# Second staging buffer for the combine weights of the last batch, with one completion semaphore per buffer

A Trainium2 kernel in raw Bass, reviewed for correctness before it was run.

## The reference

~~~python
import numpy as np
import jax
import jax.numpy as jnp
def _softmax(x, axis=-1):
    return jax.nn.softmax(x, axis=axis)
def _gelu(x):
    return jax.nn.gelu(x, approximate=True)
def _silu(x):
    return jax.nn.silu(x)
def _sigmoid(x):
    return jax.nn.sigmoid(x)
def _layernorm(x, axis=-1, eps=1e-05):
    m = jnp.mean(x, axis=axis, keepdims=True)
    v = jnp.var(x, axis=axis, keepdims=True)
    return (x - m) / jnp.sqrt(v + eps)
def _scatter_add(tgt, idx, src, axis=0):
    return tgt.at[idx].add(src)
def _segment_sum(src, seg, n):
    return jax.ops.segment_sum(src, seg, n)
kernel_name = 'mk_perceiver_d1_seqx_r2_f1a7f1'
def setup_inputs(seed: int=0):
    np.random.seed(seed)
    _w = jnp.asarray
    def _rec_inputs():
        import jax
        import jax.numpy as jnp
        _rk = jax.random.key(seed)
        x = -0.0003929 + 0.9999 * jax.random.normal(jax.random.fold_in(_rk, 1), (2, 512, 512), jnp.float32)
        _lenS = 512 - jax.random.randint(jax.random.fold_in(_rk, 7), (2,), 0, max(1, 512 // 4) + 1, jnp.int32)
        _lenS2 = 8192 - jax.random.randint(jax.random.fold_in(_rk, 8), (2,), 0, max(1, 8192 // 4) + 1, jnp.int32)
        _ctx_1024P = jax.random.normal(jax.random.fold_in(_rk, 11), (2, 16, 512), jnp.float32)
        _ctx_1024c = jax.random.dirichlet(jax.random.fold_in(_rk, 511), 0.3 * jnp.ones((16,), jnp.float32), (2, 8192))
        _ctx_1024t = jnp.einsum('bsk,bkd->bsd', _ctx_1024c, _ctx_1024P)
        _ctx_1024t = _ctx_1024t * jax.lax.rsqrt(jnp.mean(jnp.square(_ctx_1024t)) + 1e-12) * 0.953939
        ctx_1024 = 2.81802e-05 + 1.00001 * (_ctx_1024t + 0.3 * jax.random.normal(jax.random.fold_in(_rk, 611), (2, 8192, 512), jnp.float32))
        return (x, ctx_1024, _lenS2)
    x, ctx_1024, _lenS2 = _rec_inputs()
    def _L0_xattn_setup():
        import jax, jax.numpy as jnp
        import numpy as np
        NEG = -10000000000000.0
        key = jax.random.key(seed)
        ks = jax.random.split(key, 7)
        B, L, D, E = (8, 1024, 512, 512)
        Q = jax.random.normal(ks[0], (B, L, D), dtype=jnp.float32)
        K = jax.random.normal(ks[1], (B, L, D), dtype=jnp.float32)
        V = jax.random.normal(ks[2], (B, L, D), dtype=jnp.float32)
        query_pad_idxs = jax.random.randint(ks[3], (B,), 0, L)
        key_pad_idxs = jax.random.randint(ks[4], (B,), 0, L)
        W = jax.random.normal(ks[5], (E, D), dtype=jnp.float32) / np.sqrt(D)
        b = jax.random.normal(ks[6], (E,), dtype=jnp.float32) * 0.01
        return {'Q': Q, 'K': K, 'V': V, 'query_pad_idxs': query_pad_idxs, 'key_pad_idxs': key_pad_idxs, 'W': W, 'b': b}
    _L0_xattn_all = _L0_xattn_setup()
    _L0_xattn_in = {k: v for k, v in _L0_xattn_all.items() if k in ('W', 'b')}
    del _L0_xattn_all
    def _L0_attn_setup():
        import jax, jax.numpy as jnp
        import numpy as np
        import math
        N_HEAD = 16
        HEAD_QKV = 512
        WM_DECAY_LENGTH = 1024
        WM_DECAY_RATE = 1.0
        WM_ECHOIC = 16
        def decay_weight_matrix(n):
            dl = WM_DECAY_LENGTH - WM_ECHOIC + 1
            nums = jnp.linspace(0.0, 1.0, dl)
            decay_values = 1.0 - jnp.power(nums, 1.0 / (np.e * WM_DECAY_RATE))
            decay_values = jnp.concatenate([jnp.ones(WM_ECHOIC - 1), decay_values])
            decay_values = decay_values[:n]
            idx = jnp.arange(n)[:, None] - jnp.arange(n)[None, :]
            mat = decay_values[jnp.clip(idx, 0, n - 1)]
            return jnp.tril(mat).astype(jnp.float32)
        key = jax.random.key(seed)
        k1, k2, k3 = jax.random.split(key, 3)
        B, T, C = (2, 1024, 512)
        x = jax.random.normal(k1, (B, T, C), dtype=jnp.float32)
        W_attn = jax.random.normal(k2, (C, 3 * HEAD_QKV), dtype=jnp.float32) * (1.0 / math.sqrt(C))
        W_proj = jax.random.normal(k3, (HEAD_QKV, C), dtype=jnp.float32) * (1.0 / math.sqrt(HEAD_QKV))
        return {'x': x, 'W_attn': W_attn, 'W_proj': W_proj}
    _L0_attn_all = _L0_attn_setup()
    _L0_attn_in = {k: v for k, v in _L0_attn_all.items() if k in ('W_attn', 'W_proj')}
    del _L0_attn_all
    def _L0_ffn_setup():
        import jax, jax.numpy as jnp
        import numpy as np
        B, SEQ, DIM = (2, 2048, 512)
        E, S = (8, 256)
        HID = 4 * DIM
        SCALE = DIM ** 0.5
        def rmsnorm(x, gamma):
            n = jnp.linalg.norm(x, axis=-1, keepdims=True)
            return x / jnp.maximum(n, 1e-12) * SCALE * gamma
        key = jax.random.key(seed)
        ks = jax.random.split(key, 4)
        w_init = lambda k, shape: jax.random.normal(k, shape, dtype=jnp.float32) * 0.02
        return {'x': jax.random.normal(ks[0], (B, SEQ, DIM), dtype=jnp.float32), 'norm_gamma': jnp.ones((DIM,), jnp.float32), 'slot_norm_gamma': jnp.ones((DIM,), jnp.float32), 'slot_embeds': jax.random.normal(ks[1], (E, S, DIM), dtype=jnp.float32), 'w1': w_init(ks[2], (E, DIM, HID)), 'b1': jnp.zeros((E, HID), jnp.float32), 'w2': w_init(ks[3], (E, HID, DIM)), 'b2': jnp.zeros((E, DIM), jnp.float32)}
    _L0_ffn_all = _L0_ffn_setup()
    _L0_ffn_in = {k: v for k, v in _L0_ffn_all.items() if k in ('norm_gamma', 'slot_norm_gamma', 'slot_embeds', 'w1', 'b1', 'w2', 'b2')}
    del _L0_ffn_all
    return {'x': x, 'ctx_1024': ctx_1024, '_lenS2': _lenS2, 'L0_xattn_W': _L0_xattn_in['W'], 'L0_xattn_b': _L0_xattn_in['b'], 'L0_attn_W_attn': _L0_attn_in['W_attn'], 'L0_attn_W_proj': _L0_attn_in['W_proj'], 'L0_ffn_norm_gamma': _L0_ffn_in['norm_gamma'], 'L0_ffn_slot_norm_gamma': _L0_ffn_in['slot_norm_gamma'], 'L0_ffn_slot_embeds': _L0_ffn_in['slot_embeds'], 'L0_ffn_w1': _L0_ffn_in['w1'], 'L0_ffn_b1': _L0_ffn_in['b1'], 'L0_ffn_w2': _L0_ffn_in['w2'], 'L0_ffn_b2': _L0_ffn_in['b2']}
def reference(x, ctx_1024, _lenS2, L0_xattn_W, L0_xattn_b, L0_attn_W_attn, L0_attn_W_proj, L0_ffn_norm_gamma, L0_ffn_slot_norm_gamma, L0_ffn_slot_embeds, L0_ffn_w1, L0_ffn_b1, L0_ffn_w2, L0_ffn_b2):
    import jax
    import jax.numpy as jnp
    def _L0_xattn_ref(Q, K, V, query_pad_idxs, key_pad_idxs, W, b):
        import jax, jax.numpy as jnp
        import numpy as np
        NEG = -10000000000000.0
        B, Lq, D = Q.shape
        Lk = K.shape[1]
        scale = 1.0 / jnp.sqrt(jnp.asarray(D, dtype=Q.dtype))
        scores = jnp.einsum('bqd,bkd->bqk', Q, K) * scale
        qpos = jnp.arange(Lq)[None, :, None]
        kpos = jnp.arange(Lk)[None, None, :]
        mask = (qpos >= query_pad_idxs[:, None, None]) & (kpos >= key_pad_idxs[:, None, None])
        scores = jnp.where(mask, jnp.asarray(NEG, scores.dtype), scores)
        attn = jax.nn.softmax(scores, axis=2)
        out = jnp.einsum('bqk,bkd->bqd', attn, V)
        return out @ W.T + b
    def _L0_attn_ref(x, W_attn, W_proj):
        import jax, jax.numpy as jnp
        import numpy as np
        import math
        N_HEAD = 16
        HEAD_QKV = 512
        WM_DECAY_LENGTH = 1024
        WM_DECAY_RATE = 1.0
        WM_ECHOIC = 16
        def decay_weight_matrix(n):
            dl = WM_DECAY_LENGTH - WM_ECHOIC + 1
            nums = jnp.linspace(0.0, 1.0, dl)
            decay_values = 1.0 - jnp.power(nums, 1.0 / (np.e * WM_DECAY_RATE))
            decay_values = jnp.concatenate([jnp.ones(WM_ECHOIC - 1), decay_values])
            decay_values = decay_values[:n]
            idx = jnp.arange(n)[:, None] - jnp.arange(n)[None, :]
            mat = decay_values[jnp.clip(idx, 0, n - 1)]
            return jnp.tril(mat).astype(jnp.float32)
        B, T, C = x.shape
        hd = HEAD_QKV // N_HEAD
        qkv = x @ W_attn
        q, k, v = jnp.split(qkv, 3, axis=-1)
        q = q.reshape(B, T, N_HEAD, hd).transpose(0, 2, 1, 3)
        k = k.reshape(B, T, N_HEAD, hd).transpose(0, 2, 1, 3)
        v = v.reshape(B, T, N_HEAD, hd).transpose(0, 2, 1, 3)
        att = jnp.einsum('bhqd,bhkd->bhqk', q, k) * (1.0 / math.sqrt(hd))
        causal = jnp.tril(jnp.ones((T, T), dtype=bool))
        att = jnp.where(causal, att, -jnp.inf)
        att = jax.nn.softmax(att, axis=-1)
        att = att * decay_weight_matrix(T)
        y = jnp.einsum('bhqk,bhkd->bhqd', att, v)
        y = y.transpose(0, 2, 1, 3).reshape(B, T, HEAD_QKV)
        return y @ W_proj
    def _L0_ffn_ref(x, norm_gamma, slot_norm_gamma, slot_embeds, w1, b1, w2, b2):
        import jax, jax.numpy as jnp
        import numpy as np
        B, SEQ, DIM = (2, 2048, 512)
        E, S = (8, 256)
        HID = 4 * DIM
        SCALE = DIM ** 0.5
        def rmsnorm(x, gamma):
            n = jnp.linalg.norm(x, axis=-1, keepdims=True)
            return x / jnp.maximum(n, 1e-12) * SCALE * gamma
        xn = rmsnorm(x, norm_gamma)
        sn = rmsnorm(slot_embeds, slot_norm_gamma)
        logits = jnp.einsum('bnd,esd->bnes', xn, sn)
        dispatch = jax.nn.softmax(logits, axis=1)
        b, n, e, s = logits.shape
        combine = jax.nn.softmax(logits.reshape(b, n, e * s), axis=-1)
        slots = jnp.einsum('bnd,bnes->besd', xn, dispatch)
        h = jnp.einsum('besd,edh->besh', slots, w1) + b1[None, :, None, :]
        h = jax.nn.gelu(h, approximate=False)
        eo = jnp.einsum('besh,ehd->besd', h, w2) + b2[None, :, None, :]
        eo = eo.reshape(b, e * s, DIM)
        out = jnp.einsum('bmd,bnm->bnd', eo, combine)
        return out
    x = x + _L0_xattn_ref(_layernorm(x, axis=-1), ctx_1024, ctx_1024, _lenS2, _lenS2, L0_xattn_W, L0_xattn_b)
    x = x + _L0_attn_ref(_layernorm(x, axis=-1), L0_attn_W_attn, L0_attn_W_proj)
    x = x + _L0_ffn_ref(_layernorm(x, axis=-1), L0_ffn_norm_gamma, L0_ffn_slot_norm_gamma, L0_ffn_slot_embeds, L0_ffn_w1, L0_ffn_b1, L0_ffn_w2, L0_ffn_b2)
    return x
_drawn_inputs = setup_inputs
def setup_inputs(seed=0):
    import zlib
    import numpy as np
    out = dict(_drawn_inputs(seed))
    spreads = {'L0_ffn_norm_gamma': (1.0, 0.2),
     'L0_ffn_slot_norm_gamma': (1.0, 0.2),
     'L0_ffn_b1': (0.0, 0.1),
     'L0_ffn_b2': (0.0, 0.1)}
    factors = {'L0_xattn_b': 5.706}
    for name, (base, spread) in spreads.items():
        noise = np.random.default_rng([zlib.crc32(name.encode()), seed]).standard_normal(out[name].shape)
        drawn = base * np.exp(spread * noise) if base else spread * noise
        out[name] = jnp.asarray(drawn.astype(out[name].dtype))
    for name, factor in factors.items():
        out[name] = (out[name] * factor).astype(out[name].dtype)
    return out
~~~

## The kernel before

This version passed the check below.

Parts that the change does not touch are left out, as marked.

~~~python
from contextlib import ExitStack
import concourse.bass as bass
from concourse import mybir
ALU = mybir.AluOpType
ACT = mybir.ActivationFunctionType
AX = mybir.AxisListType
F32 = mybir.dt.float32
F16 = mybir.dt.float16
BF16 = mybir.dt.bfloat16
I32 = mybir.dt.int32
P = 128
D = 512
DC = D // P
B = 2
NQ = 512
QT = NQ // P
T = B * QT
NK = 8192
KT = NK // P
CT = 4
KC = KT // CT
H = 16
HD = D // H
E = 8
ES = 256
M = E * ES
HID = 2048
HC = HID // 512
MC = M // 512
UP = 32.0
DOWN = 1.0 / (UP * UP)
EXP_UP = 7.0
NEG = -1e13
EPS = 1e-5
MASKED = -1e30
C_ID = 0
C_ONE = C_ID + P
C_SET = C_ONE + P
C_QPOS = C_SET
C_KPOS = C_QPOS + NQ
C_DECAY = C_SET
C_CAUSAL = C_DECAY + QT * P
C_END = C_CAUSAL + P
C_BLOCKS = C_END
C_ALL = C_BLOCKS + 6 * P
BLOCK_AT = {0: 0, 1: 4 * P, 3: 7 * P, 2: 8 * P}
N_CTX = B * 2 * KC
N_WO, N_WQ, N_WK, N_WV, N_WP = range(N_CTX, N_CTX + 5)
N_EXP = N_CTX + 5
GROUPS = B * MC
COMBINED = [[], []] + [[c] for c in range(MC)] + [[c, c + 1] for c in range(MC, GROUPS, 2)]
SMALL = 8
def products_after(n):
    if isinstance(n, int) and n >= N_CTX:
        if n < N_EXP:
            return 4 * N_CTX + SMALL * (n + 1 - N_CTX)
        return 4 * N_CTX + SMALL * 5 + 4 * (n + 1 - N_EXP)
    return 4 * n + 4
def program(nc, x, ctx_stream, square_stream, expert_stream, lens, xattn_b, gamma, slot_gamma,
            slot_embeds, b1, b2, consts, out):
    with ExitStack() as ctx:
        def sb(name, shape, dt):
            return ctx.enter_context(nc.sbuf_tensor(name, shape, dt))
        def sem(name):
            return ctx.enter_context(nc.semaphore(name))
        def dram(name, shape, dt):
            return nc.dram_tensor(name, shape, dt, kind="Internal").ap()
        psum = ctx.enter_context(nc.psum_tensor("psum", [P, 8, 512], F32))
        S = sb("S", [P, KT, 512], F32)
        A = sb("A", [P, 16, 512], F32)
        raw = sb("raw", [P, 2, CT * 512], F32)
        whi = sb("whi", [P, 2, CT, 512], F16)
        wlo = sb("wlo", [P, 2, CT, 512], F16)
        cst = sb("cst", [P, C_END], F32)
        run_max = sb("run_max", [P, 512], F32)
# ... lines 76 to 87 left out
        causal16 = sb("causal16", [P, P], BF16)
        one16 = sb("one16", [P, 2], F16)
        bn6 = sb("bn6", [P, T, 6], F32)
        mean_var = sb("mean_var", [P, T, 2], F32)
# ... lines 92 to 100 left out
        row_max = sb("row_max", [P, QT], F32)
        row_part = sb("row_part", [P, MC, QT], F32)
        row_bias = sb("row_bias", [P, B, QT], F32)
        row_sum = sb("row_sum", [P, B, QT, MC], F32)
        row_rec = sb("row_rec", [P, T], F32)
        sq_sum = sb("sq_sum", [P, T + M // P], F32)
# ... lines 107 to 110 left out
        decay = cst[:, C_DECAY:C_DECAY + QT * P]
        def view(buf, at, n, dt, *dims):
            v = buf[:, at:at + n, :].rearrange("p a b -> p (a b)")
            if dt != F32:
                v = v.bitcast(dt)
            names = "abc"[:len(dims)]
            if len(dims) > 1:
                v = v.rearrange(f"p ({' '.join(names)}) -> p {' '.join(names)}", **dict(zip(names, dims)))
            return v
        def flat(v):
            return v.rearrange("p a n -> p (a n)")
        NH = B * H
        qT = [view(A, 4 * i, 4, F16, DC, T * P) for i in range(2)]
        pp = [[view(A, 8 + 4 * u + 2 * i, 2, F16, CT, 512) for i in range(2)] for u in range(2)]
        x_nat = [view(S, 16, 4, F32, QT, 512), view(A, 12, 4, F32, QT, 512)]
        resid = view(S, 0, 8, F32, T, 512)
        tT = [view(S, 8 + 4 * i, 4, F16, DC, T * P) for i in range(2)]
        nat = view(S, 16, 8, F32, T, 512)
        q_stack = view(S, 24, 16, F16, B, H, NQ)
        k_stack = view(S, 40, 16, F16, B, H, NQ)
        o_nat = view(S, 56, 8, F32, T, 512)
        v_nat = [view(S, 56 + 4 * i, 4, F16, NH, QT, HD) for i in range(2)]
        y_nat = view(S, 16, 8, F32, QT, NH, HD)
        qk = [[view(A, 8 * w + 4 * i, 4, F16, B, DC, NQ) for i in range(2)] for w in range(2)]
        a_flat = flat(A[:, :, :])
        NB = QT * (QT + 1) // 2 * P
        prob = [a_flat[:, u * NB:(u + 1) * NB] for u in range(2)]
        prob_t = [a_flat[:, (2 + u) * NB:(3 + u) * NB] for u in range(2)]
        prob_16 = [[a_flat[:, (4 + u) * NB:(5 + u) * NB].bitcast(F16)[:, i * NB:(i + 1) * NB]
                    for i in range(2)] for u in range(2)]
        xn_nat = [view(S, 24 + 4 * i, 4, F16, T, 512) for i in range(2)]
        snT = [view(S, 48 + 8 * i, 8, F16, DC, M) for i in range(2)]
        L = view(S, 32, 16, F32, MC, QT, 512)
        se_nat = [view(S, at, 8, F32, M // P // 2, 512) for at in (24, 40)]
        disp = view(A, 0, 4, F32, QT, 512)
        disp_16 = [[view(A, 4 + 4 * u + 2 * i, 2, F16, QT, 512) for i in range(2)] for u in range(2)]
        comb = view(A, 12, 4, F32, QT, 512)
        slots = view(S, 16, 4, F32, DC, 512)
        slots_16 = view(S, 20, 4, F16, 2, DC, 512)
        comb_16 = [whi[:, 0, :, :], wlo[:, 0, :, :]]
        e_slots = [view(S, 8 + 4 * u, 4, F16, 2, DC, 512) for u in range(2)]
        e_comb = [view(S, 16 + 4 * u, 4, F16, 2, 4, 512) for u in range(2)]
        hid = view(S, 24, 4, F32, CT, 512)
        hid_16 = [[view(S, 28 + 4 * u + 2 * i, 2, F16, CT, 512) for i in range(2)] for u in range(2)]
        eo = view(S, 56, 4, F32, 4, 512)
        eo_16 = [view(S, 44 + 2 * i, 2, F16, 4, 512) for i in range(2)]
        b2_rows = view(S, 48, 8, F32, E, 512)
        b1_cols = run_max[:, 0:E * HID // P]
        o_scratch = dram("o_scratch", [P, QT * 512], F32)
        slots_dram = dram("slots_dram", [E, P, 2, DC, B, ES], F16)
        comb_dram = dram("comb_dram", [E, P, 2, B, 2, NQ], F16)
        raw_loaded = [sem(f"raw_loaded{u}") for u in range(2)]
        split_hi = sem("split_hi")
        split_lo = sem("split_lo")
        products = sem("products")
        const_loaded = sem("const_loaded")
        x_loaded = [sem(f"x_loaded{b}") for b in range(B)]
        dve_step = sem("dve_step")
        setup_done = sem("setup_done")
        stats_ready = sem("stats_ready")
        var_ready = sem("var_ready")
# ... lines 172 to 220 left out
        logit_kept = sem("logit_kept")
        row_biased = sem("row_biased")
        cmax_ready = sem("cmax_ready")
        max_mm = sem("max_mm")
        sum_mm = sem("sum_mm")
        max_diag = sem("max_diag")
        sum_diag = sem("sum_diag")
        disp_shift = sem("disp_shift")
        disp_exp = sem("disp_exp")
        disp_hi = sem("disp_hi")
        disp_lo = sem("disp_lo")
        slot_mm = sem("slot_mm")
        slot_kept = sem("slot_kept")
        slot_hi = sem("slot_hi")
        slot_lo = sem("slot_lo")
        first_moved = sem("first_moved")
        slot_moved = sem("slot_moved")
        comb_exp = sem("comb_exp")
        comb_turned = sem("comb_turned")
        comb_hi = sem("comb_hi")
        comb_lo = sem("comb_lo")
        comb_moved = sem("comb_moved")
        bias_loaded = sem("bias_loaded")
        e_slots_in = [sem(f"e_slots_in{u}") for u in range(2)]
        e_comb_in = [sem(f"e_comb_in{u}") for u in range(2)]
        hid_done = sem("hid_done")
        hid_hi = sem("hid_hi")
        hid_lo = sem("hid_lo")
        eo_kept = sem("eo_kept")
        eo_half_hi = sem("eo_half_hi")
        eo_half_lo = sem("eo_half_lo")
        eo_hi = sem("eo_hi")
        eo_lo = sem("eo_lo")
        comb_mm = sem("comb_mm")
        comb_kept = sem("comb_kept")
        stored = sem("stored")
        def numerators(g):
            b, mc = divmod(g, MC)
            return L[:, mc, :, :] if b == B - 1 else comb
        block = ctx.enter_context(nc.Block())
        TURN_X, TURN_O, TURN_HN, TURN_Y = (range(T * i, T * (i + 1)) for i in range(4))
        late = ([("sn", t) for t in range(QT)] + [("xn", t) for t in range(QT)]
                + [("sn", t) for t in range(QT, M // P)] + [("xn", t) for t in range(QT, T)])
        TURN_SN = [4 * T + late.index(("sn", t)) for t in range(M // P)]
        TURN_XN = [4 * T + late.index(("xn", t)) for t in range(T)]
        TURN_BANK = [n % 4 for n in range(5 * T)] + [2 + n % 2 for n in range(len(late) - T)]
        def beside(g):
            tiles = range(QT * (g + 1), QT * (g + 2))
            return ("sn", tiles) if g + 1 < MC else ("xn", range(QT, T)) if g + 1 == MC else ("", range(0))
        ROWS_X, ROWS_HN, ROWS_XN = 0, T, 2 * T
        SCORE_BANKS = [(0, [(0, 0), (2, P)]), (1, [(1, 0)]), (2, [(3, 0)])]
        SCORE_COL = {q: n for n, q in enumerate([0, 2, 1, 3])}
        TURN_BANKS = [(3, [(0, 0)]), (4, [(1, 0), (3, 3 * P)]), (5, [(2, 0)])]
        PROB_AT = {q: q * (q + 1) // 2 * P for q in range(QT)}
        STACKED = 16 * (P // HD) ** 2
        N_CHUNKS = N_EXP + 2 * E * HC
        @block.sync
        def _(sp):
            x_rows = x.rearrange("b (t p) d -> p (b t) d", p=P)
            def load(u, src):
                sp.dma_start(raw[:, u, :], src).then_inc(raw_loaded[u], 16)
# ... lines 282 to 311 left out
            for w, (stack, done, parts) in enumerate(((q_stack, q_stacked, (0, 0, 1, 1)),
# ... lines 313 to 317 left out
                for j in range(P // HD):
                    for g, part in enumerate(parts):
                        sp.dma_start(stack[HD * g:HD * (g + 1), :, j::P // HD, :],
                                     qk[w][part][HD * j:HD * (j + 1), :, :, :]
                                     ).then_inc(done, 16)
            sp.wait_ge(head_scores, len(SCORE_BANKS) * H)
            for i in range(2):
                half = slice(M // 2 * i, M // 2 * (i + 1))
                sp.dma_start(se_nat[i], slot_embeds[half, :].rearrange("(t p) d -> p t d", p=P)).then_inc(se_loaded, 16)
            sp.wait_ge(split_lo, N_EXP)
            load((N_EXP + 1) % 2, expert_stream[1])
            def load_expert(e, u, what):
                if what == "slots":
                    sp.dma_start(e_slots[u].rearrange("p a b n -> p (a b n)"),
                                 slots_dram[bass.ds(e, 1)].rearrange("e p a c b s -> p (e a c b s)")
                                 ).then_inc(e_slots_in[u], 16)
                else:
                    sp.dma_start(e_comb[u].rearrange("p a b n -> p (a b n)"),
                                 comb_dram[bass.ds(e, 1)].rearrange("e p a b m n -> p (e a b m n)")
                                 ).then_inc(e_comb_in[u], 16)
            def store_combine(g):
                b, mc = divmod(g, MC)
                sp.wait_ge(comb_lo, 4 * (g + 1))
                for part in range(2):
                    sp.dma_start(comb_dram[2 * mc:2 * mc + 2, :, part, b, :, :].rearrange("e p m n -> p e (m n)"),
                                 comb_16[part].rearrange("p (e m) n -> p e (m n)", e=2)).then_inc(comb_moved, 16)
            def store_slots(g):
                b, mc = divmod(g, MC)
                sp.wait_ge(slot_lo, g + 1)
                for e in range(2 * mc, 2 * mc + 2):
                    for part in range(2):
                        sp.dma_start(slots_dram[e, :, part, :, b, :],
                                     slots_16[:, part, :, (e % 2) * ES:(e % 2 + 1) * ES]
                                     ).then_inc(slot_moved if e else first_moved, 16)
            for g in range(GROUPS):
                for c in COMBINED[g][:1]:
                    store_combine(c)
                if g:
                    store_slots(g - 1)
                for c in COMBINED[g][1:]:
                    store_combine(c)
                if g == GROUPS - 2:
                    sp.wait_ge(first_moved, 32 * B)
                    sp.wait_ge(logit_mm, QT * GROUPS)
                    load_expert(0, 0, "slots")
                    sp.dma_start(b1_cols, b1).then_inc(bias_loaded, 16)
                    sp.dma_start(b2_rows, b2.partition_broadcast(P)).then_inc(bias_loaded, 16)
                    load(N_EXP % 2, expert_stream[2])
            store_slots(GROUPS - 1)
            def expert_loads(e, u, first=False, last=False):
                for s in range(3 if first else 2, 8 if last else 10):
                    n = N_EXP + s
                    sp.wait_ge(split_lo, 8 * e + n - 1)
                    load(n % 2, expert_stream[bass.ds(8 * e + s, 1)].rearrange("a p n -> p (a n)"))
                    if s == 3 and first:
                        sp.wait_ge(slot_moved, 64 * GROUPS - 32 * B)
                        sp.wait_ge(comb_moved, 32 * GROUPS)
                        load_expert(e, u, "comb")
                    if s == 3 and not last:
                        load_expert(e + 1, 1 - u, "slots")
                    if s == 8:
                        if not first:
                            sp.wait_ge(comb_mm, T * e)
                        load_expert(e + 1, 1 - u, "comb")
            expert_loads(0, 0, first=True)
            with sp.Fori(0, E // 2 - 1) as i:
                expert_loads(2 * i + 1, 1)
                expert_loads(2 * i + 2, 0)
            expert_loads(E - 1, 1, last=True)
            out_rows = out.rearrange("b (t p) d -> p (b t) d", p=P)
            for t in range(T):
                sp.wait_ge(comb_kept, T * (E - 1) + t + 1)
                sp.dma_start(out_rows[:, t, :], resid[:, t, :]).then_inc(stored, 16)
            sp.wait_ge(stored, 16 * T)
        @block.gpsimd
        def _(pool):
            for b in range(B):
                if b:
# ... lines 396 to 423 left out
        def _(act):
            def hi_part(pair, u):
                n = 2 * pair + u
                act.wait_ge(raw_loaded[u], 16 * pair + 16)
                if not (isinstance(n, int) and n < 2):
                    act.wait_ge(products, products_after(n - 2))
                nc.scalar.activation(flat(whi[:, u, :, :]), raw[:, u, :], ACT.Copy, scale=UP).then_inc(split_hi, 1)
            roots = [0]
            def square_root(b):
# ... lines 433 to 436 left out
            def turn_hi(order, tiles, dst, scale):
                for t in tiles:
                    act.wait_ge(turned, order[t] + 1)
                    nc.scalar.activation(dst[:, :, t * P:(t + 1) * P],
                                         psum[:, TURN_BANK[order[t]], :].rearrange("p (c n) -> p c n", c=DC),
                                         ACT.Copy, scale=scale).then_inc(turned_hi, 1)
            square_root(0)
            hi_part(0, 0)
# ... lines 445 to 447 left out
            for b in range(B):
# ... lines 449 to 455 left out
                def probabilities(i, u):
# ... lines 457 to 464 left out
                    act.nop(nofuse=True)
                    nc.scalar.activation(pp[u][0], s, ACT.Copy).then_inc(p_hi, 1)
                start += KC // 2
                nc.scalar.activation(table[:, b:b + 1], exp_up[:, 0:1], ACT.Exp)
                if b:
                    act.wait_ge(products, products_after(N_CTX // B - 1))
                for k in range(CT):
                    head_of = tile_shifted if k < CT - 1 else shifted
                    act.wait_ge(head_of, (CT - 1) * b + k + 1 if k < CT - 1 else KC * b + 1)
                    last = nc.scalar.activation(S[:, k, :], S[:, k, :], ACT.Exp, bias=exp_up[:, 0:1],
                                                scale=DOWN / D ** 0.5)
                    if k < CT - 1:
                        last.then_inc(tile_exp, 1)
                        act.wait_ge(tile_exp, (CT - 1) * b + k + 1)
                    else:
                        last.then_inc(exp_done, 1)
                        act.wait_ge(exp_done, KC * b + 1)
                    nc.scalar.activation(pp[0][0][:, k, :], S[:, k, :], ACT.Copy).then_inc(
                        tile_hi if k < CT - 1 else p_hi, 1)
                hi_part(start, 1)
                if b == 0:
# ... lines 486 to 498 left out
            def qkv_high(n, t, dst):
                act.wait_ge(products, products_after(n - 1) + t + 1)
                src = psum[:, 4 + t % 4, :]
                if len(dst.shape) == 3:
                    src = src.rearrange("p (h d) -> p h d", h=H)
                nc.scalar.activation(dst, src, ACT.Copy, scale=1.0 / UP).then_inc(qkv_hi, 1)
            for w, n in enumerate((N_WQ, N_WK)):
                for t in range(T):
# ... lines 507 to 529 left out
            def head_high(g, u):
                act.wait_ge(head_decayed, g + 1)
                if not (isinstance(g, int) and g < 2):
                    act.wait_ge(head_y, g - 1)
                nc.scalar.activation(prob_16[u][0], prob_t[u], ACT.Copy).then_inc(head_hi, 1)
            act.wait_ge(q_stacked, STACKED)
            act.wait_ge(k_stacked, STACKED)
# ... lines 537 to 564 left out
            def scale_slots(i):
                act.wait_ge(sn_factors, i + 1)
                for t in range(4 * i, 4 * i + 4):
                    rows = se_nat[t // 8][:, t % 8, :]
                    nc.scalar.activation(rows, rows, ACT.Copy, scale=sq_rec[:, T + t:T + t + 1]).then_inc(sn_scaled, 1)
            act.wait_ge(se_loaded, 32)
            slot_squares(0)
# ... lines 572 to 584 left out
                    turn_hi(TURN_XN, tiles, tT[0], UP)
            def disp_high(g):
                act.wait_ge(disp_shift, g + 1)
                nc.scalar.activation(disp, disp, ACT.Exp, bias=exp_up[:, 0:1]).then_inc(disp_exp, 1)
                act.wait_ge(disp_exp, g + 1)
                if g >= 2:
                    act.wait_ge(slot_mm, 4 * (g - 1))
                nc.scalar.activation(disp_16[g % 2][0], disp, ACT.Copy).then_inc(disp_hi, 1)
            def combine_exp(g):
                b, mc = divmod(g, MC)
                act.wait_ge(row_biased, b + 1)
                if b:
                    act.wait_ge(disp_shift, g + 1)
                elif g:
                    act.wait_ge(comb_turned, 4 * g)
                for q in range(QT):
                    last = nc.scalar.activation(numerators(g)[:, q, :], L[:, mc, q, :], ACT.Exp,
                                                bias=row_bias[:, b, q:q + 1],
                                                accum_out=row_sum[:, b, q, mc:mc + 1])
                last.then_inc(comb_exp, 1)
            def combine_high(g):
                if g:
                    act.wait_ge(comb_moved, 32 * g)
                for m in range(4):
                    act.wait_ge(comb_turned, 4 * g + m + 1)
                    nc.scalar.activation(comb_16[0][:, m, :], psum[:, 2 + m % 2, :], ACT.Copy).then_inc(comb_hi, 1)
            def slots_high(g):
                act.wait_ge(slot_kept, 4 * g + 4)
                if g:
                    act.wait_ge(first_moved, 32 * ((g - 1) // MC + 1))
                    act.wait_ge(slot_moved, 64 * g - 32 * ((g - 1) // MC + 1))
                nc.scalar.activation(slots_16[:, 0, :, :], slots, ACT.Copy).then_inc(slot_hi, 1)
            def keep_logits(g, rows):
                b, mc = divmod(g, MC)
                if b:
                    act.wait_ge(disp_shift, g - MC + 1)
                    act.wait_ge(comb_exp, g - MC + 1)
                for q in rows:
                    act.wait_ge(logit_mm, QT * g + q + 1)
                    nc.scalar.activation(L[:, mc, q, :], psum[:, q % 2, :], ACT.Copy,
                                         scale=DOWN).then_inc(logit_kept, 1)
            def tokens_high(b):
                for t in range(QT * b, QT * (b + 1)):
                    act.wait_ge(rows_ready, ROWS_XN + t + 1)
                    nc.scalar.activation(xn_nat[0][:, t, :], nat[:, t, :], ACT.Copy, scale=UP).then_inc(xn_hi, 1)
            for g in range(-2, GROUPS):
                combined = COMBINED[g] if g >= 0 else []
                for c in combined[:1]:
                    combine_exp(c)
# ... lines 634 to 657 left out
            def chunk_high(e, s):
                n = N_EXP + s
                act.wait_ge(raw_loaded[n % 2], 16 * (4 * e + n // 2 + 1))
                act.wait_ge(products, products_after(N_EXP - 1) + 4 * (8 * e + s - 1))
                nc.scalar.activation(flat(whi[:, n % 2, :, :]), raw[:, n % 2, :], ACT.Copy, scale=UP).then_inc(split_hi, 1)
            def hidden(e, hc, s):
                q = HC * e + hc
# ... lines 665 to 672 left out
                act.wait_ge(hid_done, CT * q + CT)
                nc.scalar.activation(hid_16[hc % 2][0], hid, ACT.Copy, scale=UP).then_inc(hid_hi, 1)
            def out_high(e):
                act.wait_ge(eo_kept, 4 * e + 4)
                if not (isinstance(e, int) and e == 0):
                    act.wait_ge(comb_mm, T * e)
                nc.scalar.activation(eo_16[0], eo, ACT.Copy).then_inc(eo_hi, 1)
            def expert(e, first=False, last=False):
                chunk_high(e, 2)
                if not first:
                    out_high(e - 1)
                hidden(e, 1, 1)
                chunk_high(e, 3)
                chunk_high(e, 4)
                hidden(e, 2, 3)
                chunk_high(e, 5)
                chunk_high(e, 6)
                hidden(e, 3, 5)
                chunk_high(e, 7)
                if not last:
                    chunk_high(e, 8)
                    hidden(e + 1, 0, -1)
                    chunk_high(e, 9)
            act.wait_ge(comb_moved, 32 * GROUPS)
            chunk_high(0, 1)
            act.wait_ge(bias_loaded, 32)
            hidden(0, 0, 0)
            expert(0, first=True)
            with act.Fori(1, E - 1) as e:
                expert(e)
            expert(E - 1, last=True)
            act.wait_ge(eo_kept, 4 * E - 2)
            act.wait_ge(comb_mm, T * (E - 1))
            nc.scalar.activation(eo_16[0][:, 0:2, :], eo[:, 0:2, :], ACT.Copy).then_inc(eo_half_hi, 1)
            act.wait_ge(eo_kept, 4 * E)
            nc.scalar.activation(eo_16[0][:, 2:4, :], eo[:, 2:4, :], ACT.Copy).then_inc(eo_hi, 1)
        @block.vector
        def _(dve):
            steps = [0]
            def link(ins):
                steps[0] += 1
                ins.then_inc(dve_step, 1)
                dve.wait_ge(dve_step, steps[0])
            def lo_part(pair, u):
                dve.wait_ge(split_hi, 2 * pair + u + 1)
                nc.vector.scalar_tensor_tensor(flat(wlo[:, u, :, :]), raw[:, u, :], UP, flat(whi[:, u, :, :]),
                                               ALU.mult, ALU.subtract).then_inc(split_lo, 1)
            roots = [0]
# ... lines 721 to 745 left out
            def diagonals():
                return nc.vector.tensor_tensor(diag[:, :, :], ident.unsqueeze(1).broadcast_to([P, 4, P]),
                                               col[:, :].unsqueeze(2).broadcast_to([P, 4, P]), ALU.mult)
            def layernorm_x(b):
# ... lines 750 to 762 left out
            for b in range(B):
# ... lines 764 to 798 left out
                for k in range(1, CT):
                    nc.vector.tensor_tensor(S[:, k, :], S[:, k, :], bcast[:, :], ALU.subtract).then_inc(
                        tile_shifted if k < CT - 1 else shifted, 1)
                for k in range(CT):
                    if k < CT - 1:
                        dve.wait_ge(tile_hi, (CT - 1) * b + k + 1)
                    else:
                        dve.wait_ge(p_hi, KC * b + 1)
                    nc.vector.tensor_tensor(pp[0][1][:, k, :], S[:, k, :], pp[0][0][:, k, :],
                                            ALU.subtract).then_inc(tile_lo if k < CT - 1 else p_lo, 1)
                def shift(i, u):
                    s = S[:, bass.ds(CT * (2 * i + u - KC * (2 * b + 1)), CT), :]
# ... lines 811 to 848 left out
            def keep_projection(n, tiles):
                for t in tiles:
                    dve.wait_ge(products, products_after(n - 1) + t + 1)
                    nc.vector.scalar_tensor_tensor(resid[:, t, :], psum[:, 4 + t % 4, :], DOWN, resid[:, t, :],
                                                   ALU.mult, ALU.add).then_inc(proj_kept, 1)
                    dve.wait_ge(proj_kept, (T if n == N_WP else 0) + t + 1)
                    b = t // QT
                    statistics(resid[:, QT * b:QT * (b + 1), :], t)
# ... lines 857 to 897 left out
            def head_decay(u, cols, factors):
                blocks = psum[:, TURN_BANKS[0][0]:TURN_BANKS[-1][0] + 1, :].rearrange("p a n -> p (a n)")
                return nc.vector.tensor_tensor(prob_t[u][:, cols], blocks[:, cols], factors, ALU.mult)
            def head_reciprocal(g, u):
                if not isinstance(g, int) or g >= 2:
# ... lines 903 to 949 left out
            def rms_factors(cols):
# ... lines 951 to 953 left out
                link(nc.vector.reciprocal(sq_rec[:, cols], sq_root[:, cols]))
                return nc.vector.tensor_scalar(sq_rec[:, cols], sq_rec[:, cols], D ** 0.5, None, ALU.mult)
            def rms_tokens(b):
                tiles = range(QT * b, QT * (b + 1))
# ... lines 958 to 991 left out
            def column_maxima(g):
                mc = g % MC
                dve.wait_ge(logit_kept, QT * (g + 1))
                nc.vector.tensor_reduce(bcast[:, :], L[:, mc, :, :].rearrange("p q n -> p n q"),
# ... lines 996 to 1003 left out
            def row_maxima(g):
                b, mc = divmod(g, MC)
                dve.wait_ge(logit_kept, QT * (g + 1))
                link(nc.vector.tensor_reduce(row_part[:, mc, :], L[:, mc, :, :], AX.X, ALU.max))
                if mc == MC - 1:
                    link(nc.vector.tensor_reduce(row_max[:, :], row_part[:, :, :].rearrange("p m q -> p q m"),
                                                 AX.X, ALU.max))
                    nc.vector.tensor_scalar(row_bias[:, b, :], row_max[:, :], -1.0, EXP_UP, ALU.mult,
                                            ALU.add).then_inc(row_biased, 1)
            def disp_subtract(g):
                mc = g % MC
                if g:
                    dve.wait_ge(disp_lo, g)
                dve.wait_ge(max_mm, 2 * g + 2)
                nc.vector.tensor_tensor(disp, L[:, mc, :, :],
                                        psum[:, 5, :].unsqueeze(1).broadcast_to([P, QT, 512]),
                                        ALU.subtract).then_inc(disp_shift, 1)
            def disp_sums(g):
                dve.wait_ge(sum_mm, 2 * g + 1)
                link(nc.vector.reciprocal(col[:, :], psum[:, 4, 0:8].rearrange("p (a n) -> p a n", n=2)[:, :, 0]))
                diagonals().then_inc(sum_diag, 1)
                dve.wait_ge(sum_mm, 2 * g + 2)
                link(nc.vector.tensor_copy(qneg[:, :], psum[:, 5, :]))
                if g:
                    dve.wait_ge(slot_lo, g)
            def keep_slots(g, c):
                dve.wait_ge(slot_mm, 4 * g + c + 1)
                nc.vector.tensor_tensor(slots[:, c, :], psum[:, 6 + c % 2, :], qneg[:, :],
                                        ALU.mult).then_inc(slot_kept, 1)
            def combine_low(g, pieces=range(4)):
                for m in pieces:
                    dve.wait_ge(comb_hi, 4 * g + m + 1)
                    nc.vector.tensor_tensor(comb_16[1][:, m, :], psum[:, 2 + m % 2, :], comb_16[0][:, m, :],
                                            ALU.subtract).then_inc(comb_lo, 1)
            turn_lo_beside(*beside(0))
            slot_factors(3)
            for g in range(-1, GROUPS):
                if g + 1 < GROUPS:
                    if g + 1 < GROUPS - 1:
                        column_maxima(g + 1)
                    disp_maxima(g + 1)
                    if g == 0:
                        disp_low(0)
                        tokens_low(0)
                    if (g + 1) % MC < MC - 1 or g + 1 == GROUPS - 1:
                        row_maxima(g + 1)
                    disp_subtract(g + 1)
                if g < 0:
                    continue
                disp_sums(g)
                keep_slots(g, 0)
                keep_slots(g, 1)
                for c in COMBINED[g][:1]:
                    combine_low(c, range(0, 2))
# ... lines 1058 to 1066 left out
                keep_slots(g, 3)
                if (g + 2) % MC == MC - 1 and g + 2 < GROUPS - 1:
                    row_maxima(g + 2)
                for c in COMBINED[g][1:]:
# ... lines 1071 to 1076 left out
            def chunk_low(e, s):
                n = N_EXP + s
                dve.wait_ge(split_hi, 8 * e + n + 1)
                nc.vector.scalar_tensor_tensor(flat(wlo[:, n % 2, :, :]), raw[:, n % 2, :], UP,
                                               flat(whi[:, n % 2, :, :]), ALU.mult, ALU.subtract).then_inc(split_lo, 1)
            def hidden_low(e, hc):
                dve.wait_ge(hid_hi, HC * e + hc + 1)
                nc.vector.scalar_tensor_tensor(hid_16[hc % 2][1], hid, UP, hid_16[hc % 2][0],
                                               ALU.mult, ALU.subtract).then_inc(hid_lo, 1)
            def keep_out(e):
                for r in range(4):
                    dve.wait_ge(products, products_after(N_EXP - 1) + 4 * (8 * e + (8 if not isinstance(e, int) or e < E - 1 else 7) + 1))
                    nc.vector.scalar_tensor_tensor(eo[:, r, :], psum[:, 4 + r, :], 1.0 / UP,
                                                   flat(b2_rows[:, bass.ds(e, 1), :]), ALU.mult, ALU.add).then_inc(eo_kept, 1)
# ... lines 1091 to 1135 left out
        def _(pe):
            def product(out_, lhs, rhs, start, stop):
                nc.tensor.matmul(out_, lhs[0], rhs[0], start=start, stop=False)
                nc.tensor.matmul(out_, lhs[0], rhs[1], start=False, stop=False)
                return nc.tensor.matmul(out_, lhs[1], rhs[0], start=False, stop=stop)
            def turn(order, tiles, src):
                for t in tiles:
# ... lines 1143 to 1154 left out
            def rows_of(buf):
                return lambda t, c: buf[:, t, c * P:(c + 1) * P]
            w = [[x_[:, u, :, :] for x_ in (whi, wlo)] for u in range(2)]
            pe.wait_ge(const_loaded, 32)
            turn(TURN_X, range(0, QT), rows_of(x_nat[0]))
            pe.wait_ge(turned_lo, QT)
            for b in range(B):
# ... lines 1162 to 1198 left out
                def first_values(i):
                    pe.wait_ge(split_lo, 2 * i + 1)
                    for k in range(CT):
                        if k < CT - 1:
                            pe.wait_ge(tile_lo, (CT - 1) * b + k + 1)
                        else:
                            pe.wait_ge(p_lo, KC * b + 1)
                        for q in range(QT):
# ... lines 1207 to 1225 left out
            def project(n, order, tiles):
                pe.wait_ge(split_lo, n + 1)
                for t in tiles:
                    pe.wait_ge(turned_lo, order[t] + 1)
                    if t >= 4:
                        pe.wait_ge(proj_kept, (T if n == N_WP else 0) + t - 3)
                    for c in range(DC):
                        last = product(psum[:, 4 + t % 4, :], [x_[:, c, t * P:(t + 1) * P] for x_ in tT],
# ... lines 1234 to 1341 left out
            def logits(g, rows):
                b, mc = divmod(g, MC)
                pe.wait_ge(turned_lo, max(TURN_SN[QT * mc + QT - 1] if b == 0 else 0, TURN_XN[QT * b + QT - 1]) + 1)
                for q in rows:
                    if QT * g + q >= 2:
# ... lines 1347 to 1385 left out
            for g in range(-2, GROUPS):
# ... lines 1387 to 1398 left out
                if g < 0:
                    continue
                pe.wait_ge(xn_lo, QT * (g // MC + 1))
                dispatch_sums(g)
                slot_products(g, 0)
# ... lines 1404 to 1437 left out
            def combine(e, u, nth, halves=False):
# ... lines 1439 to 1441 left out
                for t in range(T):
                    b, q = divmod(t, QT)
                    if halves and q == 0:
                        pe.wait_ge(*((eo_lo, E) if b else (eo_half_lo, 1)))
                    if t >= 4:
                        pe.wait_ge(comb_kept, T * e + t - 3)
# ... lines 1448 to 1452 left out
            def expert(e, u, nth, first=False, last=False):
# ... lines 1454 to 1464 left out
                if not last:
                    pe.wait_ge(e_slots_in[1 - u], 16 * (nth + (1 if u == 1 else 0)))
                    first_products(e + 1, 0, -1 , 1 - u)
                    second_products(e, 3, 8)
# ... lines 1469 to 1481 left out
def kernel(**inputs):
# ... lines 1483 to 1538 left out
    handles = {k: nc.dram_tensor(f"in_{k}", v.shape, mybir.dt.from_np(v.dtype), kind="ExternalInput").ap()
               for k, v in arrays.items()}
    out = nc.dram_tensor("out", a["x"].shape, F32, kind="ExternalOutput").ap()
# ... lines 1542 to 1545 left out
~~~

## The change

The combine weights of each group are split into fp16 high and low parts, staged in SBUF and moved to `comb_dram`. With one staging pair, each group's split has to wait for the previous group's store. In the last batch the numerators stay in `L`, which leaves `comb` free, so that space becomes a second staging pair and groups 4 to 7 alternate between the two. `comb_moved` becomes one semaphore per pair, and the waits count only the stores made from that pair.

~~~diff
--- before.py
+++ after.py
@@ -146,9 +146,9 @@
         disp_16 = [[view(A, 4 + 4 * u + 2 * i, 2, F16, QT, 512) for i in range(2)] for u in range(2)]
         comb = view(A, 12, 4, F32, QT, 512)
         slots = view(S, 16, 4, F32, DC, 512)
         slots_16 = view(S, 20, 4, F16, 2, DC, 512)
-        comb_16 = [whi[:, 0, :, :], wlo[:, 0, :, :]]
+        comb_16 = [[whi[:, 0, :, :], wlo[:, 0, :, :]], [view(A, 12 + 2 * i, 2, F16, 4, 512) for i in range(2)]]
         e_slots = [view(S, 8 + 4 * u, 4, F16, 2, DC, 512) for u in range(2)]
         e_comb = [view(S, 16 + 4 * u, 4, F16, 2, 4, 512) for u in range(2)]
         hid = view(S, 24, 4, F32, CT, 512)
         hid_16 = [[view(S, 28 + 4 * u + 2 * i, 2, F16, CT, 512) for i in range(2)] for u in range(2)]
@@ -238,9 +238,9 @@
         comb_exp = sem("comb_exp")
         comb_turned = sem("comb_turned")
         comb_hi = sem("comb_hi")
         comb_lo = sem("comb_lo")
-        comb_moved = sem("comb_moved")
+        comb_moved = [sem(f"comb_moved{u}") for u in range(2)]
         bias_loaded = sem("bias_loaded")
         e_slots_in = [sem(f"e_slots_in{u}") for u in range(2)]
         e_comb_in = [sem(f"e_comb_in{u}") for u in range(2)]
         hid_done = sem("hid_done")
@@ -256,8 +256,12 @@
         stored = sem("stored")
         def numerators(g):
             b, mc = divmod(g, MC)
             return L[:, mc, :, :] if b == B - 1 else comb
+        def staging(g):
+            return g % 2 if g // MC == B - 1 else 0
+        def staged_before(g, u):
+            return sum(staging(h) == u for h in range(g))
         block = ctx.enter_context(nc.Block())
         TURN_X, TURN_O, TURN_HN, TURN_Y = (range(T * i, T * (i + 1)) for i in range(4))
         late = ([("sn", t) for t in range(QT)] + [("xn", t) for t in range(QT)]
                 + [("sn", t) for t in range(QT, M // P)] + [("xn", t) for t in range(QT, T)])
@@ -339,9 +343,10 @@
                 b, mc = divmod(g, MC)
                 sp.wait_ge(comb_lo, 4 * (g + 1))
                 for part in range(2):
                     sp.dma_start(comb_dram[2 * mc:2 * mc + 2, :, part, b, :, :].rearrange("e p m n -> p e (m n)"),
-                                 comb_16[part].rearrange("p (e m) n -> p e (m n)", e=2)).then_inc(comb_moved, 16)
+                                 comb_16[staging(g)][part].rearrange("p (e m) n -> p e (m n)", e=2)
+                                 ).then_inc(comb_moved[staging(g)], 16)
             def store_slots(g):
                 b, mc = divmod(g, MC)
                 sp.wait_ge(slot_lo, g + 1)
                 for e in range(2 * mc, 2 * mc + 2):
@@ -370,9 +375,10 @@
                     sp.wait_ge(split_lo, 8 * e + n - 1)
                     load(n % 2, expert_stream[bass.ds(8 * e + s, 1)].rearrange("a p n -> p (a n)"))
                     if s == 3 and first:
                         sp.wait_ge(slot_moved, 64 * GROUPS - 32 * B)
-                        sp.wait_ge(comb_moved, 32 * GROUPS)
+                        for u in range(2):
+                            sp.wait_ge(comb_moved[u], 32 * staged_before(GROUPS, u))
                         load_expert(e, u, "comb")
                     if s == 3 and not last:
                         load_expert(e + 1, 1 - u, "slots")
                     if s == 8:
@@ -602,13 +608,13 @@
                                                 bias=row_bias[:, b, q:q + 1],
                                                 accum_out=row_sum[:, b, q, mc:mc + 1])
                 last.then_inc(comb_exp, 1)
             def combine_high(g):
-                if g:
-                    act.wait_ge(comb_moved, 32 * g)
+                if staged_before(g, staging(g)):
+                    act.wait_ge(comb_moved[staging(g)], 32 * staged_before(g, staging(g)))
                 for m in range(4):
                     act.wait_ge(comb_turned, 4 * g + m + 1)
-                    nc.scalar.activation(comb_16[0][:, m, :], psum[:, 2 + m % 2, :], ACT.Copy).then_inc(comb_hi, 1)
+                    nc.scalar.activation(comb_16[staging(g)][0][:, m, :], psum[:, 2 + m % 2, :], ACT.Copy).then_inc(comb_hi, 1)
             def slots_high(g):
                 act.wait_ge(slot_kept, 4 * g + 4)
                 if g:
                     act.wait_ge(first_moved, 32 * ((g - 1) // MC + 1))
@@ -692,9 +698,9 @@
                 if not last:
                     chunk_high(e, 8)
                     hidden(e + 1, 0, -1)
                     chunk_high(e, 9)
-            act.wait_ge(comb_moved, 32 * GROUPS)
+            act.wait_ge(comb_moved[0], 32 * staged_before(GROUPS, 0))
             chunk_high(0, 1)
             act.wait_ge(bias_loaded, 32)
             hidden(0, 0, 0)
             expert(0, first=True)
@@ -1032,9 +1038,10 @@
                                         ALU.mult).then_inc(slot_kept, 1)
             def combine_low(g, pieces=range(4)):
                 for m in pieces:
                     dve.wait_ge(comb_hi, 4 * g + m + 1)
-                    nc.vector.tensor_tensor(comb_16[1][:, m, :], psum[:, 2 + m % 2, :], comb_16[0][:, m, :],
+                    nc.vector.tensor_tensor(comb_16[staging(g)][1][:, m, :], psum[:, 2 + m % 2, :],
+                                            comb_16[staging(g)][0][:, m, :],
                                             ALU.subtract).then_inc(comb_lo, 1)
             turn_lo_beside(*beside(0))
             slot_factors(3)
             for g in range(-1, GROUPS):
~~~

## The check

The check is the build for the chip, then a run in the instruction-level simulator with its race detector on. The run must end, and the outputs must be finite and agree with the reference within bounds. The ways it can end:

A. it passes
B. a data race: two accesses to the same memory (SBUF, PSUM or DRAM) that nothing orders, a PSUM bank conflict among them
C. a semaphore race: a wait that different increments can meet, or an increment or clear that is not ordered with a wait and can change what the wait sees
D. deadlock or hang: instructions wait on each other for ever, whether the build finds the cycle, the simulator stops, or the run times out
E. NaN or inf turns up in an output or on the way
F. wrong values: finite, but they differ from the reference by more than the check allows
G. a read of memory that was never written or still holds another tile's data, or an access out of bounds
H. the build refuses the kernel: no space, an operand or instruction that the hardware rules do not allow, or a check of the builder such as low-precision accumulation
I. the chip stops the program with an error

## The review, before the run

**Staging arithmetic.** MC = 4 and GROUPS = 8. `staging(g)` is 0 for groups 0–4 and 6, and 1 for groups 5 and 7. `staged_before(8, 0)` is 6 and `staged_before(8, 1)` is 2, so the totals are 192 and 64. Each `store_combine` adds 32 to one semaphore, so these match.

**Reuse of the pairs.** `combine_high(6)` waits `comb_moved[0]` ≥ 160, which is groups 0–4. `combine_high(7)` waits `comb_moved[1]` ≥ 32, which is group 5. In both cases the next store on that semaphore depends on the wait itself, so no other increment can meet it. DVE writes the low half only after `comb_hi`, so it inherits the ordering.

**New memory, A[12..15].** It overlaps `comb`, last used by group 3. ACT passes `comb_turned` ≥ 16 in `combine_high(3)`, before `combine_high(5)`. `disp` and `disp_16` end at A[11], and no expert view lies in A. Shape and dtype follow `disp_16`, and the rearrange for the DMA is contiguous. Safe.

**Weaker wait before `chunk_high(0, 1)`.** It overwrites `whi[:, 0]`, which holds pair 0 only, so 192 is enough. `wlo[:, 0]` follows through `split_hi`. One more semaphore fits easily.

**`expert_loads` on the sync engine.** This place deserves the least trust. Its signature is `expert_loads(e, u, first=False, last=False)`, and `u` is the expert's buffer index. The new code inside it is `for u in range(2): sp.wait_ge(comb_moved[u], ...)`. Python has no loop scope, so `u` is 1 from there to the end of the call.

The only call with `first=True` is `expert_loads(0, 0, first=True)`. From s = 3 on it issues:
- `load_expert(e, u, "comb")`: expert 0's weights go to `e_comb[1]`, signalling `e_comb_in[1]` instead of index 0.
- `load_expert(e + 1, 1 - u, "slots")`: expert 1's slots go to `e_slots[0]`, signalling `e_slots_in[0]`, instead of `e_slots[1]`.
- At s = 8, expert 1's combine weights go to `e_comb[0]`.

The first write does not race: `e_comb[1]` is S[20..23], the old `slots_16`, and `slot_moved` has been awaited.

The second is a race. `e_slots[0]` holds expert 0's slots, which PE reads in its first products for all four hidden chunks. Before this DMA, SP has waited for `split_lo` ≥ 71 (the split of chunk 1), `slot_moved` and `comb_moved`. None of these follows PE's expert 0 first products. ACT issues `chunk_high(0, 1)` before `hidden(0, 0, 0)`, and that split needs only older products. Hidden chunks 2 and 3 need stream chunks 3 and 5. Chunk 3's load is issued just before the bad DMA and chunk 5's after it, and neither load waits for PE to finish with the slots. So PE reads S[8..11] while an unordered 1 MiB DMA overwrites it.

**What would follow.** Near the end of expert 0, PE waits on `e_slots_in[1 - u]`, index 1, for expert 1's slots. Nothing has incremented it. `hidden(1, 0, -1)` then starves, `chunk_high(0, 9)` behind it never runs, and `split_lo` stops at 78. SP blocks at expert 1's s = 3, which needs 79, before any later slot load. The run would hang if the race did not stop it.

`e_slots_in[0]` also gets a second 16 that nothing orders after PE's first wait on it. That increment comes at DMA completion, after the conflicting write has begun.

**Order of failure.** The overwrite of `e_slots[0]` comes early in expert 0 and the stall at its end, so a detector working during the run reports the race first. A detector that reports only after the run would let the hang show first. Numerics are unchanged, and wrong values cannot reach the output before either failure.

Chances: A 2%, B 64%, C 6%, D 23%, E 1%, F 2%, G 1%, H 1%, I 0%.

Forecast: B.

## The result

The version failed with a data race.

~~~text
RaceCondition: Single-core race (core 0)
WRITE(S) without proper synchronization with prior op READ(S) which is PE instruction #6605, but this WRITE is only synchronized with PE instructions through #6530. The current op is SDMA packets on HWDGE queue of SP (qSPDynamicHW) engines 0,1,2,3,4,5,6,7,8,9,10,11,12,13,14,15 (#170 on engine 0).
Prior Instruction I-7994 :  PE Matmult out=[dt.float32@psum_set+1024:[[4096, 128], [1, 512]]] in=[dt.float16@S_set+8192:[[65536, 128], [1, 512]], dt.float16@wlo_set+256:[[4096, 128], [1, 128]]] start_tensor_calc=False stop_tensor_calc=False tile_size=(128, 128) tile_position=(0, 0) 
Current Instruction I-223 :  SP DMACopy out=[dt.float16@S_set+8192:[[65536, 128], [1, 4096]]] in=[dt.float16@slots_dram_set+524288:[[4096, 128], [1, 4096]]] queue=qSPDynamicHW mode=Copy oob_is_err=True cce_op=AluOpType.bypass single_packet=False ant_dge_precooked=True  update:S[e_slots_in0]+=16
~~~

## The repair

A later version passed the same check. Against the failing version:

~~~diff
--- before.py
+++ after.py
@@ -370,20 +370,20 @@
                     load(N_EXP % 2, expert_stream[2])
             store_slots(GROUPS - 1)
             def expert_loads(e, u, first=False, last=False):
                 for s in range(3 if first else 2, 8 if last else 10):
                     n = N_EXP + s
                     sp.wait_ge(split_lo, 8 * e + n - 1)
                     load(n % 2, expert_stream[bass.ds(8 * e + s, 1)].rearrange("a p n -> p (a n)"))
                     if s == 3 and first:
                         sp.wait_ge(slot_moved, 64 * GROUPS - 32 * B)
-                        for u in range(2):
-                            sp.wait_ge(comb_moved[u], 32 * staged_before(GROUPS, u))
+                        for pair in range(2):
+                            sp.wait_ge(comb_moved[pair], 32 * staged_before(GROUPS, pair))
                         load_expert(e, u, "comb")
                     if s == 3 and not last:
                         load_expert(e + 1, 1 - u, "slots")
                     if s == 8:
                         if not first:
                             sp.wait_ge(comb_mm, T * e)
                         load_expert(e + 1, 1 - u, "comb")
             expert_loads(0, 0, first=True)
             with sp.Fori(0, E // 2 - 1) as i:
~~~

## Why

**The fault.** The sync engine's `expert_loads(e, u, first=False, last=False)` takes `u` as the expert's buffer index. The change put `for u in range(2):` with `sp.wait_ge(comb_moved[u], 32 * staged_before(GROUPS, u))` inside that function. A Python loop does not scope its variable, so after the loop `u` is 1 for the rest of the call.

Only `expert_loads(0, 0, first=True)` takes that branch. Up to s = 3 its `u` is 0. After the loop, three loads use the wrong index:
- `load_expert(e, u, "comb")` sends expert 0's combine weights to `e_comb[1]`.
- `load_expert(e + 1, 1 - u, "slots")` sends expert 1's slots to `e_slots[0]`.
- At s = 8, expert 1's combine weights go to `e_comb[0]`.

**How the message comes about.** The writer's addresses identify the second of these.
- A partition of `S` holds 64 · 512 fp32, or 65536 fp16, which is the partition step shown. `S_set+8192` in fp16 is fp32 element 4096, which is S[8], the start of `e_slots[0]`. The 4096 fp16 elements cover S[8..11].
- One expert in `slots_dram` takes 128 · 2 · 4 · 2 · 256 = 524288 elements, so `slots_dram_set+524288` is expert 1.
- `update:S[e_slots_in0]+=16` shows the buffer index as 0, where the index before the change was 1.

The reader is a PE matmul that takes 512 columns at the same `S_set+8192`, the high part of slot chunk 0. Its other operand is `wlo_set+256` with 128 columns, which lies in `wlo[:, 0]` (a slot is 4 · 512 = 2048 elements). It is thus a `lhs[1]`, `rhs[0]` matmul of `product`. N_EXP is 69, so `wlo[:, 0]` holds the odd-numbered chunks of the expert stream.

Before the write, SP had waited for `split_lo` ≥ 72 − 1 = 71, then `slot_moved` and `comb_moved`. A count of 71 says that chunk 1 of expert 0 has been split. The only products that split waits for are older than expert 0's, so none of these waits covers PE's use of expert 0's slots. The tool says the same: the write is ordered after PE only through #6530, and the read is #6605.

**The repair.** It renames the loop variable to `pair` in both lines, the `for` and the wait. The wait values and their order are unchanged. `u` stays 0, so expert 0's combine weights go to `e_comb[0]`, expert 1's slots to `e_slots[1]`, and its combine weights to `e_comb[1]`, as before the change. This is a cure: the DMA no longer writes the memory PE is reading, and no ordering had to be added.

Nothing else was altered. The staging pair in `A`, the split of `comb_moved` and all the new counts stand in the version that passed, so they had no part in the failure.

**Not settled.** The printed lines do not fix which odd chunk of expert 0 the reported read belongs to. What would follow without the detector was not run. By the code, PE would wait for `e_slots_in[1]`, which nothing has incremented. SP would stop at expert 1's s = 3, where it needs `split_lo` ≥ 79 and 78 is the last value reached.

## On a chip

Yes: the DMA would put expert 1's slots over expert 0's with nothing to hold it until PE has finished multiplying with them, so expert 0's hidden values could be wrong, and by the code the run would then stall on `e_slots_in[1]`. That rests on the code and on the Trainium skill's "Trainium Architecture — The Big Picture", which says that engines meet only through semaphores and that unsynchronised access to the same memory is a real hazard. It was not run on a chip.

## The review in hindsight

The review was right in cause, place and letter. The deciding step was to treat the loop variable as a rebinding of a parameter: "Python has no loop scope, so `u` is 1 from there to the end of the call." It then followed each later use of `u` in the one call with `first=True` and named the overwritten buffer, `e_slots[0]` at S[8..11], and the signal `e_slots_in[0]`. The addresses and the `update` field of the tool's message confirm both.

It also separated the misdirected load that does not race, expert 0's weights into `e_comb[1]`, from the one that does by asking what SP had waited for before each.

Its choice between race and hang rested on the overwrite coming early in expert 0 and the stall at its end. The run bears out that the race is reported first. The predicted stall was never reached, so that part remains reasoning from the code.

## What to carry to other kernels

When a change adds a loop inside an existing Python function that emits instructions, compare the loop variable with the function's parameters and with every later use of that name. A rebound buffer index can send correct-looking DMAs to the wrong buffer and the wrong semaphore, and the waits that guarded the intended buffer need not guard the one actually written. To confirm such a case, decode the offset and the updated semaphore in the race report back to the buffer index.
